# A change to a kernel

A Trainium2 kernel in Tile for eight cores. Each change is traced through the code before it is run; then its result is given, and at the end why.

## The inputs

From the reference program:

~~~python
kernel_name = 'mk_seq_preln_d1_jaxref_r8_77fbf1'
_drawn_inputs = setup_float32
def setup_float32(seed: int=0):
    np.random.seed(seed)
    _w = jnp.asarray
    def _L0_attn_setup():
        import jax, jax.numpy as jnp
        import numpy as np
        N_HEADS = 16
        key = jax.random.key(0)
        ks = jax.random.split(key, 9)
        B, S, D = (2, 256, 256)
        s = 0.02
        return {'X': jax.random.normal(ks[0], (B, S, D), jnp.float32), 'Wq': jax.random.normal(ks[1], (D, D), jnp.float32) * s, 'bq': jax.random.normal(ks[2], (D,), jnp.float32) * s, 'Wk': jax.random.normal(ks[3], (D, D), jnp.float32) * s, 'bk': jax.random.normal(ks[4], (D,), jnp.float32) * s, 'Wv': jax.random.normal(ks[5], (D, D), jnp.float32) * s, 'bv': jax.random.normal(ks[6], (D,), jnp.float32) * s, 'Wo': jax.random.normal(ks[7], (D, D), jnp.float32) * s, 'bo': jax.random.normal(ks[8], (D,), jnp.float32) * s}
    _L0_attn_in = _L0_attn_setup()
    def _L0_ffn_setup():
        import jax, jax.numpy as jnp
        import numpy as np
        K_TOP = 2
        key = jax.random.key(0)
        k0, k1, k2 = jax.random.split(key, 3)
        B, S, D, E, F = (4, 256, 256, 8, 256)
        x = jax.random.normal(k0, (B, S, D), dtype=jnp.float32)
        Wr = jax.random.normal(k1, (D, E), dtype=jnp.float32) * 0.02
        We = jax.random.normal(k2, (E, D, F), dtype=jnp.float32) * 0.02
        be = jnp.zeros((E, F), dtype=jnp.float32)
        return {'x': x, 'Wr': Wr, 'We': We, 'be': be}
    _L0_ffn_in = _L0_ffn_setup()
    _d = {'L0_attn_X': _L0_attn_in['X'], 'L0_attn_Wq': _L0_attn_in['Wq'], 'L0_attn_bq': _L0_attn_in['bq'], 'L0_attn_Wk': _L0_attn_in['Wk'], 'L0_attn_bk': _L0_attn_in['bk'], 'L0_attn_Wv': _L0_attn_in['Wv'], 'L0_attn_bv': _L0_attn_in['bv'], 'L0_attn_Wo': _L0_attn_in['Wo'], 'L0_attn_bo': _L0_attn_in['bo'], 'L0_ffn_Wr': _L0_ffn_in['Wr'], 'L0_ffn_We': _L0_ffn_in['We'], 'L0_ffn_be': _L0_ffn_in['be']}
    _x0 = _d['L0_attn_X']
    _d['L0_attn_X'] = jax.random.normal(jax.random.fold_in(jax.random.key(0), 1), (1, 2048, 256), dtype=_x0.dtype)
    del _x0
    return _d
def setup_float32(seed=0):
    import zlib
    import numpy as np
    out = dict(_drawn_inputs(seed))
    spreads = {'L0_ffn_be': (0.0, 0.1)}
    factors = {'L0_attn_Wq': 8.0,
     'L0_attn_bq': 8.0,
     'L0_attn_Wk': 8.0,
     'L0_attn_bk': 8.0,
     'L0_attn_Wv': 4.347,
     'L0_attn_bv': 2.722}
    for name, (base, spread) in spreads.items():
        noise = np.random.default_rng([zlib.crc32(name.encode()), seed]).standard_normal(out[name].shape)
        drawn = base * np.exp(spread * noise) if base else spread * noise
        out[name] = jnp.asarray(drawn.astype(out[name].dtype))
    for name, factor in factors.items():
        out[name] = (out[name] * factor).astype(out[name].dtype)
    return out
def setup_inputs():
    return {k: jnp.asarray(v).astype(jnp.bfloat16) for k, v in setup_float32(0).items()}
~~~

## The kernel

This version passes the check below.

~~~python
import math
from concourse import bass, mybir
from concourse.libnrt import CoreAddress, get_dma_mask_from_physical, logical_to_physical_core_id
F32 = mybir.dt.float32
BF16 = mybir.dt.bfloat16
F16 = mybir.dt.float16
I32 = mybir.dt.int32
ACT = mybir.ActivationFunctionType
ALU = mybir.AluOpType
S, D, H, DH, E = 2048, 256, 16, 16, 8
P = 128
EPS = 1e-5
NEG = -1.0e9
SHIFT = 45.0
DEN_LO, DEN_HI = 1.2e-32, 1.0e33
SAFE = P
def input_shard_spec():
    return {}
def kernel(tc, ins, outs):
    nc = tc.nc
    X = ins["L0_attn_X"][0]
    out = outs[0]
    Wq, Wk, Wv, Wo = (ins["L0_attn_W" + n][:] for n in "qkvo")
    bq, bv, bo = (ins["L0_attn_b" + n][:] for n in "qvo")
    Wr, We, be = (ins["L0_ffn_" + n][:] for n in ("Wr", "We", "be"))
    with (
        tc.sbuf_pool(name="const", bufs=1) as cp,
        tc.sbuf_pool(name="work", bufs=2) as wp,
        tc.psum_pool(name="sc", bufs=2) as scp,
        tc.psum_pool(name="oa", bufs=1) as oap,
        tc.psum_pool(name="wk", bufs=2) as wkp,
    ):
        with tc.manual_schedule():
            body(tc, nc, X, out, (Wq, Wk, Wv, Wo), (bq, bv, bo), (Wr, We, be), cp, wp, scp, oap, wkp)
def body(tc, nc, X, out, attn_w, attn_b, ffn, cp, wp, scp, oap, wkp):
    Wq, Wk, Wv, Wo = attn_w
    bq, bv, bo = attn_b
    Wr, We, be = ffn
    V, A, G, T, SP = nc.vector, nc.scalar, nc.gpsimd, nc.tensor, nc.sync
    A.preload_act_table_set("natural_log_exp_and_others")
    xq = [cp.tile([P, D], BF16, name=f"xq{t}") for t in range(2)]
    xk = [cp.tile([P, 4, D], BF16, name=f"xk{q}") for q in range(4)]
    w_sb = {n: cp.tile([P, 2, D], BF16, name=f"w{n}") for n in "qkvo"}
    bqc = cp.tile([P, 2], BF16, name="bqc")
    bvb = cp.tile([P, D], BF16, name="bvb")
    bo_z = cp.tile([P, D], BF16, name="bo_z")
    wr_sb = cp.tile([P, 2, E], BF16, name="wr_sb")
    we_sb = cp.tile([P, 2, E, D], BF16, name="we_sb")
    be_sb = cp.tile([E, D], BF16, name="be_sb")
    Xk = X.rearrange("(q j p) d -> q p j d", q=4, p=P)
    Xq = X.rearrange("(t p c) d -> c t p d", t=2, c=8)
    def wsrc(w):
        return w.rearrange("(a p) d -> p a d", p=P)
    A.dma_start(out=w_sb["q"][:], in_=wsrc(Wq))
    A.dma_start(out=xk[0][:, 0, :], in_=Xk[0][:, 0, :])
    A.dma_start(out=w_sb["k"][:], in_=wsrc(Wk))
    pid = SP.partition_id()
    SP.dma_start(out=xq[0][:], in_=Xq[bass.ds(pid, 1)][0, 0])
    SP.dma_start(out=bqc[:], in_=bq.rearrange("(a p) -> p a", p=P))
    SP.dma_start(out=xk[0][:, 1:4, :], in_=Xk[0][:, 1:4, :])
    SP.dma_start(out=w_sb["v"][:], in_=wsrc(Wv))
    SP.dma_start(out=xq[1][:], in_=Xq[bass.ds(pid, 1)][0, 1])
    SP.dma_start(out=bvb[:], in_=bv.partition_broadcast(P))
    SP.dma_start(out=xk[1][:], in_=Xk[1])
    SP.dma_start(out=w_sb["o"][:], in_=wsrc(Wo))
    SP.dma_start(out=xk[2][:], in_=Xk[2])
    SP.dma_start(out=xk[3][:], in_=Xk[3])
    SP.dma_start(out=wr_sb[:], in_=Wr.rearrange("(a p) e -> p a e", p=P))
    SP.dma_start(out=be_sb[:], in_=be)
    for a in range(2):
        SP.dma_start(out=we_sb[:, a], in_=We.rearrange("e (a p) f -> a p e f", p=P)[a])
    warm = cp.tile([P, 512], BF16, name="warm")
    G.memset(warm[:], 0.0)
    identf = cp.tile([P, P], F16, name="identf")
    identb = cp.tile([P, P], BF16, name="identb")
    for t in (identb, identf):
        G.memset(t[:], 0.0)
        G.affine_select(out=t[:], in_=t[:], compare_op=ALU.not_equal, fill=1.0, base=0,
                        pattern=[[-1, P]], channel_multiplier=1)
    epst = cp.tile([P, 1], F32, name="epst")
    G.memset(epst[:], EPS)
    hsel = cp.tile([P, 4, 1], F32, name="hsel")
    G.memset(hsel[:], 1.0)
    for half in range(2):
        sl = slice(64 * half, 64 * half + 64)
        G.affine_select(out=hsel[sl], in_=hsel[sl], compare_op=ALU.is_ge, fill=0.0, base=0,
                        pattern=[[-16, 4], [0, 1]], channel_multiplier=1)
        G.affine_select(out=hsel[sl], in_=hsel[sl], compare_op=ALU.is_ge, fill=0.0, base=15,
                        pattern=[[16, 4], [0, 1]], channel_multiplier=-1)
    bqf = cp.tile([P, 2], F32, name="bqf")
    W0 = P + 8
    mt = cp.tile([P, W0], F32, name="mt")
    kind = cp.tile([P, P], BF16, name="kind")
    qind = cp.tile([P, 4, 16], BF16, name="qind")
    G.memset(mt[:], 0.0)
    G.memset(qind[:], 0.0)
    for half in range(2):
        sl = slice(64 * half, 64 * half + 64)
        G.affine_select(out=mt[sl], in_=mt[sl], compare_op=ALU.is_ge, fill=NEG, base=7,
                        pattern=[[-1, W0]], channel_multiplier=8)
        G.affine_select(out=qind[sl], in_=qind[sl], compare_op=ALU.not_equal, fill=1.0, base=0,
                        pattern=[[0, 4], [-1, 16]], channel_multiplier=1)
    gpid = G.partition_id()
    G.tensor_copy(out=kind[:], in_=mt[:, bass.ds(7 - gpid, P)])
    G.tensor_copy(out=bqf[:], in_=bqc[:])
    vp = [cp.tile([P, 4, H, 32], BF16, name=f"vp{q}") for q in range(4)]
    iota8 = cp.tile([P, E], F32, name="iota8")
    row0 = cp.tile([P, P], BF16, name="row0")
    ones = cp.tile([P, 1], F16, name="ones")
    G.memset(ones[:], 1.0)
    ok = [cp.tile([P, 4, 4, 1], F16, name=f"ok{t}") for t in range(2)]
    flag = [cp.tile([1, 1], I32, name=f"flag{t}") for t in range(2)]
    wT = {n: cp.tile([P, 2, D], BF16, name=f"wT{n}") for n in "qkvo"}
    def transpose_w(n, eng, early=False):
        if early:
            ps = scp.tile([P, 2, 2, D], BF16, name="sc")[:, 0]
        else:
            ps = wkp.tile([P, 2, D], BF16, name="wk")[:]
        for a in range(2):
            for b in range(2):
                T.transpose(ps[:, b, a * P:(a + 1) * P], w_sb[n][:, a, b * P:(b + 1) * P], identb[:])
        evac(eng, wT[n][:], ps)
    def evac(eng, dst, src):
        if eng is A:
            A.copy(out=dst, in_=src)
        else:
            V.tensor_copy(out=dst, in_=src)
    def stats(*pairs):
        sts = [wp.tile([P, 6], F32, name="st1", bufs=8) for _ in pairs]
        for st, (_, src) in zip(sts, pairs):
            V.bn_stats(out=st[:], in_=src)
        for st, (dst, _) in zip(sts, pairs):
            V.bn_aggr(out=dst, in_=st[:])
    class Norm:
        def __init__(self, n, name):
            self.mv = cp.tile([P, n, 2], F32, name="mv" + name)
            self.r = cp.tile([P, n], F32, name="r" + name)
            self.nm = cp.tile([P, n], F32, name="n" + name)
        def nmr(self):
            G.tensor_tensor(out=self.nm[:], in0=self.mv[:, :, 0], in1=self.r[:], op=ALU.mult)
            G.tensor_scalar(out=self.nm[:], in0=self.nm[:], scalar1=-1.0, scalar2=None, op0=ALU.mult)
        def rstd(self):
            A.activation(self.r[:], self.mv[:, :, 1], ACT.Ln, bias=epst[:, 0:1])
            A.activation(self.r[:], self.r[:], ACT.Exp, scale=-0.5)
        def apply(self, eng, i, dst, src):
            if eng is G:
                G.tensor_scalar(out=dst, in0=src, scalar1=self.r[:, i:i + 1], scalar2=self.nm[:, i:i + 1],
                                op0=ALU.mult, op1=ALU.add)
            else:
                eng.tensor_scalar(out=dst, in0=src, scalar1=self.mv[:, i, 0:1], scalar2=self.r[:, i:i + 1],
                                  op0=ALU.subtract, op1=ALU.mult)
    n_first = Norm(2, "f")
    n_k1 = Norm(1, "k01")
    n_k0 = Norm(2, "k0")
    n_q1 = Norm(1, "q1")
    n_k = {q: Norm(4, f"k{q}") for q in (1, 2, 3)}
    xqh = [cp.tile([P, D], F16, name=f"xqh{t}") for t in range(2)]
    xqT = [cp.tile([P, 2, P], F16, name=f"xqT{t}") for t in range(2)]
    qz = [[cp.tile([P, 4, P], F16, name=f"qz{t}{ch}") for ch in range(2)] for t in range(2)]
    def q_T(t):
        ps = wkp.tile([P, 2, P], F16, name="wk")
        for b in range(2):
            T.transpose(ps[:, b, :], xqh[t][:, b * P:(b + 1) * P], identf[:])
        V.tensor_copy(out=xqT[t][:], in_=ps[:])
    def q_proj(t):
        ps = wkp.tile([P, 2, 1, P], F32, name="wk")
        for ch in range(2):
            for b in range(2):
                T.matmul(ps[:, ch, 0, :], lhsT=wT["q"][:, b, ch * P:(ch + 1) * P], rhs=xqT[t][:, b, :],
                         start=(b == 0), stop=(b == 1))
        return ps
    def q_pad(t, ch, ps):
        V.scalar_tensor_tensor(
            out=qz[t][ch][:], in0=ps[:, ch].to_broadcast([P, 4, P]), scalar=bqf[:, ch:ch + 1],
            in1=hsel[:].to_broadcast([P, 4, P]), op0=ALU.add, op1=ALU.mult)
    xh = [[cp.tile([P, D], F16, name=f"xh{j}") for j in range(4 * q, 4 * q + 4)] for q in range(4)]
    xT = [cp.tile([P, 2, 4 * P], F16, name=f"xT{q}") for q in range(4)]
    kT = [cp.tile([P, 2, 4 * P], F16, name=f"kT{q}") for q in range(4)]
    def key_T(q, lo, hi, eng=V):
        n = hi - lo
        ps = wkp.tile([P, 2, n * P], F16, name="wk")
        for i in range(n):
            for b in range(2):
                T.transpose(ps[:, b, i * P:(i + 1) * P], xh[q][lo + i][:, b * P:(b + 1) * P], identf[:])
        evac(eng, xT[q][:, :, lo * P:hi * P], ps[:])
    def key_k(q, ch, lo=0, hi=4, eng=V):
        chs = [ch] if ch is not None else [0, 1]
        n = hi - lo
        ps = wkp.tile([P, len(chs), n * P], F32, name="wk")
        for i, c in enumerate(chs):
            for b in range(2):
                T.matmul(ps[:, i], lhsT=wT["k"][:, b, c * P:(c + 1) * P], rhs=xT[q][:, b, lo * P:hi * P],
                         start=(b == 0), stop=(b == 1))
        evac(eng, kT[q][:, chs[0]:chs[-1] + 1, lo * P:hi * P], ps[:])
    def key_v(q, lo, hi):
        n = hi - lo
        ps = wkp.tile([P, n, H, DH], F32, name="wk")
        for i in range(n):
            for b in range(2):
                T.matmul(ps[:, i], lhsT=xT[q][:, b, (lo + i) * P:(lo + i + 1) * P], rhs=wT["v"][:, b, :],
                         start=(b == 0), stop=(b == 1))
        V.tensor_tensor(
            out=vp[q][:, lo:hi, :, 0:16], in0=ps[:],
            in1=bvb[:].rearrange("p (o h d) -> p o h d", o=1, d=DH).to_broadcast([P, n, H, DH]), op=ALU.add)
    def key_stats(q, lo=0, hi=4):
        stats(*[(n_k[q].mv[:, i, :], xk[q][:, i, :]) for i in range(lo, hi)])
    def key_norm(q):
        n_k[q].rstd()
        n_k[q].nmr()
        for i in range(4):
            n_k[q].apply(G, i, xh[q][i][:], xk[q][:, i, :])
    spin_ps = []
    def spin(n, width=512):
        ps = spin_ps[-1]
        for _ in range(n):
            T.matmul(ps[:, 0:width], lhsT=warm[:, 0:P], rhs=warm[:, 0:width], start=True, stop=True,
                     skip_group_check=True)
    spin_ps.append(oap.tile([P, 4, P], F32, name="oacc1")[:].rearrange("p a b -> p (a b)"))
    spin(5)
    stats((n_first.mv[:, 1, :], xk[0][:, 0, :]))
    transpose_w("q", A, True)
    transpose_w("k", A, True)
    stats((n_first.mv[:, 0, :], xq[0][:]))
    n_first.rstd()
    stats((n_k1.mv[:, 0, :], xk[0][:, 1, :]))
    n_k1.rstd()
    spin(2)
    n_first.apply(V, 0, xqh[0][:], xq[0][:])
    n_first.apply(V, 1, xh[0][0][:], xk[0][:, 0, :])
    n_k1.nmr()
    n_k1.apply(G, 0, xh[0][1][:], xk[0][:, 1, :])
    q_T(0)
    key_T(0, 0, 1, A)
    stats((n_k0.mv[:, 0, :], xk[0][:, 2, :]))
    spin(2)
    ps_q = q_proj(0)
    q_pad(0, 0, ps_q)
    key_k(0, None, 0, 1, A)
    key_T(0, 1, 2, A)
    spin(2)
    G.memset(vp[0][:, :, :, 16:32], 1.0)
    G.memset(bo_z[:], 0.0)
    G.memset(row0[:], 0.0)
    G.memset(row0[0:1, :], 1.0)
    SP.dma_start(out=bo_z[0:1, :], in_=bo.unsqueeze(0))
    for q in range(1, 4):
        G.memset(vp[q][:, :, :, 16:32], 1.0)
    mine = [cp.tile([P, D], BF16, name=f"mine{t}") for t in range(2)]
    every = [cp.tile([P, 7, D], BF16, name=f"every{t}") for t in range(2)]
    for t in range(2):
        G.memset(every[t][:], 0.0)
    ov = out[0].rearrange("(t p c) d -> t p c d", t=2, c=8)
    coll = tc.collective(replica_groups=[list(range(8))], shared_outs=[e[:] for e in every], sems=2)
    cc = coll.__enter__()
    def send(t):
        for arm in tc.SwitchCoreId([mybir.EngineType.Pool], n=128):
            rank = arm.logical % 8
            base = arm.logical - rank
            dst = logical_to_physical_core_id(base, arm.node_id_4)
            if rank:
                peer = CoreAddress.from_physical(dst)
                cc.remote_dma(
                    every[t][:, rank - 1, :], mine[t][:], remote_sem=cc.sems[t], pid=peer.pnc,
                    routing_id=peer.rid, dma_engine_mask=get_dma_mask_from_physical(arm.pa.phys, dst))
            else:
                cc.wait_entry_barrier(synchronizes=[every[t][:]])
                inc = 0
                for r in range(1, 8):
                    src = logical_to_physical_core_id(base + r, arm.node_id_4)
                    inc += get_dma_mask_from_physical(src, dst).bit_count()
                cc.wait_inc(cc.sems[t], inc, acquire=[every[t][:]])
    oacc = [oap.tile([P, 4, P], F32, name=f"oacc{t}") for t in range(2)]
    def head_of(g, m):
        return (g // 2) * 8 + 2 * m + (g % 2)
    def one(t, j):
        w = P - max(16 * j - P * t, 0)
        return [(t, j, w, (0, 1))] if w <= 64 else [(t, j, w, (0,)), (t, j, w, (1,))]
    def mix(*blocks):
        return [u for b in blocks for u in b]
    units = mix(*[one(0, j) for j in range(4)], *[one(1, j) for j in range(3)])
    for j, half in zip((4, 5, 6, 7), one(1, 3) + one(1, 4)):
        units += one(0, j) + [half]
    units += mix(*[one(1, j) for j in range(5, 10)])
    for j, half in zip((12, 13), one(1, 10)):
        units += one(1, j) + [half]
    units += mix(*[one(1, j) for j in (11, 14, 15)])
    n_u = len(units)
    ptiles = {}
    def scores(u):
        t, j, w, chs = units[u]
        q, jj = divmod(j, 4)
        diag = j >= 8 * t
        ps = scp.tile([P, 2, 512], F32, name="sc")
        for ci, ch in enumerate(chs):
            for rt in range(2):
                rows = slice(64 * rt, 64 * rt + 64)
                o = ps[:, rt, ci * 4 * w:(ci + 1) * 4 * w].rearrange("p (a w) -> p a w", w=w)
                T.matmul(o, lhsT=kT[q][rows, ch, jj * P:(jj + 1) * P], rhs=qz[t][ch][rows, :, P - w:P],
                         start=(ci == 0), stop=not diag, skip_group_check=True)
                if diag:
                    T.matmul(o[:, :, 0:16], lhsT=kind[rows, :], rhs=qind[rows, :, :],
                             start=False, stop=True, skip_group_check=True)
        units_ps[u] = ps
        if u >= 2:
            exps(u)
    units_ps = {}
    def exps(u):
        t, j, w, chs = units[u]
        ps = units_ps.pop(u)
        n = len(chs)
        pt = wp.tile([P, 2, 4 * n * w], BF16, name="pt", bufs=6)
        A.activation(pt[:], ps[:, :, 0:4 * n * w], ACT.Exp, scale=0.25, bias=-SHIFT)
        ptiles[u] = pt
    started = set()
    def pv(u):
        t, j, w, chs = units[u]
        q, jj = divmod(j, 4)
        pt = ptiles.pop(u)
        for ci, ch in enumerate(chs):
            for gi in range(2):
                for m in range(4):
                    rt, a = m // 2, 2 * (m % 2) + gi
                    key = (t, m)
                    lo = ci * 4 * w + a * w
                    T.matmul(oacc[t][32 * m:32 * m + 32, 2 * ch + gi, P - w:P],
                             lhsT=vp[q][:, jj, head_of(2 * ch + gi, m), :], rhs=pt[:, rt, lo:lo + w],
                             start=key not in started, stop=True, skip_group_check=True)
                    started.add(key)
    class Tail:
        def __init__(self, t, tag=""):
            self.t = t
            self.tag = tag
            mk = lambda shape, dt, name: cp.tile(shape, dt, name=f"{name}_{t}{tag}")
            self.oT = mk([P, 2, P], BF16, "oT")
            self.x2 = mk([P, D], F32, "x2")
            self.mv = mk([P, 2], F32, "mv")
            self.rs = mk([P, 1], F32, "rs")
            self.sd = mk([P, 1], F32, "sd")
            self.lnv = mk([P, 1], F32, "lnv")
            self.x2c = mk([P, D], F16, "x2c")
            self.x2T = mk([P, 2, P], F16, "x2T")
            self.mx = mk([P, 8], F32, "mx")
            self.sub = mk([P, E + 6], F32, "sub")
            self.top = mk([P, 8], F32, "top")
            self.rep = mk([P, E + 6], F32, "rep")
            G.memset(self.sub[:, E:E + 6], 1.0)
            G.memset(self.top[:, 2:8], 1.0)
            self.el = mk([P, E], F32, "el")
            self.num = mk([P, E], F32, "num")
            self.numS = mk([P, E], F16, "numS")
            self.den = mk([P, 1], F32, "den")
            self.rd = mk([P, 1], F32, "rd")
            self.gT = mk([E, P], F16, "gT")
        def norm(self, b0, b1, tr=None):
            t, n = self.t, b1 - b0
            given = tr is not None
            if not given:
                tr = cp.tile([P, 4, n, 32], F32, name=f"tr{t}{b0}")
            rec = cp.tile([P, 4, n, 1], F32, name=f"rec{t}{b0}{self.tag}")
            on = cp.tile([P, 2, n, 2, 16], BF16, name=f"on{t}{b0}{self.tag}")
            if given:
                pass
            elif n == 4:
                V.transpose(out=tr[:].rearrange("p g b r -> p (g b r)"),
                            in_=oacc[t][:].rearrange("p g q -> p (g q)"))
            else:
                V.transpose(out=tr[:].rearrange("p g b r -> p g (b r)"), in_=oacc[t][:, :, 32 * b0:32 * b1])
            V.reciprocal(out=rec[:], in_=tr[:, :, :, 16:17])
            self.tr = tr
            for gp in range(2):
                V.tensor_tensor(
                    out=on[:, gp].rearrange("p b g d -> p g b d"), in0=tr[:, 2 * gp:2 * gp + 2, :, 0:16],
                    in1=rec[:, 2 * gp:2 * gp + 2].to_broadcast([P, 2, n, 16]), op=ALU.mult)
            if n == 4:
                V.transpose(out=self.oT[:].rearrange("p g q -> p (g q)"),
                            in_=on[:].rearrange("p h b g d -> p (h b g d)"))
            else:
                V.transpose(out=self.oT[:, :, 32 * b0:32 * b1], in_=on[:].rearrange("p h b g d -> p h (b g d)"))
        def check(self, b0, b1):
            den = self.tr[:, :, :, 16:17]
            dst = ok[self.t][:, :, b0:b1]
            V.scalar_tensor_tensor(out=dst, in0=den, scalar=DEN_HI, in1=den, op0=ALU.min, op1=ALU.is_equal)
            V.scalar_tensor_tensor(out=dst, in0=den, scalar=DEN_LO, in1=dst, op0=ALU.is_ge, op1=ALU.mult)
        def pre_out(self, pool, name):
            self.psa_t = pool.tile([P, 4, P], F32, name=name)
            self.psa = self.psa_t[:].rearrange("p a b -> p (a b)")[:, 0:D]
            T.matmul(self.psa, lhsT=identb[:], rhs=xq[self.t][:], start=True, stop=False)
            T.matmul(self.psa, lhsT=row0[:], rhs=bo_z[:], start=False, stop=False)
        def proj(self):
            for gp in range(2):
                T.matmul(self.psa, lhsT=self.oT[:, gp, :], rhs=wT["o"][:, gp, :], start=False, stop=(gp == 1))
        def center(self, keep):
            src = self.psa
            stats((self.mv[:], src))
            V.tensor_scalar(out=self.x2c[:], in0=src, scalar1=self.mv[:, 0:1], scalar2=None, op0=ALU.subtract)
            if keep:
                self.keep()
        def keep(self):
            V.tensor_copy(out=self.x2[:], in_=self.psa)
        def rstd(self):
            A.activation(self.lnv[:], self.mv[:, 1:2], ACT.Ln, bias=epst[:, 0:1])
            A.activation(self.rs[:], self.lnv[:], ACT.Exp, scale=-0.5)
            A.activation(self.sd[:], self.lnv[:], ACT.Exp, scale=0.5)
        def xpose(self):
            ps = wkp.tile([P, 2, P], F16, name="wk")
            for b in range(2):
                T.transpose(ps[:, b, :], self.x2c[:, b * P:(b + 1) * P], identf[:])
            V.tensor_copy(out=self.x2T[:], in_=ps[:])
        def logits(self):
            self.psl = wkp.tile([P, E], F32, name="wk")
            for b in range(2):
                T.matmul(self.psl[:], lhsT=self.x2T[:, b, :], rhs=wr_sb[:, b, :],
                         start=(b == 0), stop=(b == 1))
        def route_a(self):
            V.max(out=self.mx[:], in_=self.psl[:])
            V.tensor_scalar(out=self.sub[:, 0:E], in0=self.psl[:], scalar1=self.mx[:, 0:1], scalar2=None,
                            op0=ALU.subtract)
            V.tensor_scalar(out=self.top[:, 0:2], in0=self.mx[:, 0:2], scalar1=self.mx[:, 0:1], scalar2=None,
                            op0=ALU.subtract)
            V.match_replace(out=self.rep[:], in_to_replace=self.top[:], in_values=self.sub[:], imm_value=2.0)
        def route_b(self):
            A.activation(self.el[:], self.sub[:, 0:E], ACT.Exp, scale=self.rs[:, 0:1])
        def route_c(self):
            V.scalar_tensor_tensor(out=self.num[:], in0=self.rep[:, 0:E], scalar=2.0, in1=self.el[:],
                                   op0=ALU.is_equal, op1=ALU.mult)
            G.tensor_tensor(out=self.numS[:], in0=self.num[:], in1=self.sd[:].to_broadcast([P, E]), op=ALU.mult)
        def route_d(self):
            V.tensor_reduce(out=self.den[:], in_=self.num[:], op=ALU.add, axis=mybir.AxisListType.X)
            V.reciprocal(out=self.rd[:], in_=self.den[:])
            V.tensor_tensor(out=self.rd[:], in0=self.rd[:], in1=self.rs[:], op=ALU.mult)
        def gate_T(self, eng=V):
            ps = wkp.tile([E, P], F16, name="wk")
            T.transpose(ps[:], self.numS[:], identf[:])
            evac(eng, self.gT[:], ps[:])
        def expert_mm(self, ep, ps):
            for b in range(2):
                T.matmul(ps, lhsT=self.x2T[:, b, :],
                         rhs=we_sb[:, b, 2 * ep:2 * ep + 2, :].rearrange("p e f -> p (e f)"),
                         start=(b == 0), stop=(b == 1))
        def bias_mm(self, ps, start=True):
            T.matmul(ps, lhsT=self.gT[:], rhs=be_sb[:], start=start, stop=True)
    tails = [Tail(0), Tail(1)]
    t0, t1 = tails
    def proj_of(tl):
        tl.pre_out(wkp, "wk")
        tl.proj()
        tl.center(True)
    def logits_of(tl):
        tl.logits()
        tl.route_a()
    def gates_of(tl):
        tl.route_b()
        tl.route_c()
        tl.route_d()
    def bias_of(tl):
        ps = wkp.tile([P, D], F32, name="wk")
        tl.bias_mm(ps[:])
        if tl.t and tl.tag:
            V.tensor_tensor(out=gsum[0], in0=ps[:], in1=tl.acc[:], op=ALU.add)
            V.tensor_copy(out=t1.rd[:], in_=tl.rd[:])
            V.tensor_copy(out=t1.x2[:], in_=tl.x2[:])
            return
        nxt = wp.tile([P, D], F32, name="acc")
        V.tensor_tensor(out=nxt[:], in0=ps[:], in1=tl.acc[:], op=ALU.add)
        V.scalar_tensor_tensor(out=mine[tl.t][:], in0=nxt[:], scalar=tl.rd[:, 0:1], in1=tl.x2[:],
                               op0=ALU.mult, op1=ALU.add)
    def expert_of(tl, ep):
        ps = wkp.tile([P, 2, D], F32, name="wk")
        tl.expert_mm(ep, ps[:].rearrange("p e f -> p (e f)"))
        for k in range(2):
            e = 2 * ep + k
            nxt = wp.tile([P, D], F32, name="acc")
            if e == 0:
                V.tensor_scalar(out=nxt[:], in0=ps[:, k, :], scalar1=tl.num[:, 0:1], scalar2=None, op0=ALU.mult)
            else:
                V.scalar_tensor_tensor(out=nxt[:], in0=ps[:, k, :], scalar=tl.num[:, e:e + 1], in1=tl.acc[:],
                                       op0=ALU.mult, op1=ALU.add)
            tl.acc = nxt
    def guard(t):
        ps = wkp.tile([1, 16], F32, name="wk")
        T.matmul(ps[:], lhsT=ones[:], rhs=ok[t][:].rearrange("p g b o -> p (g b o)"), start=True, stop=True)
        V.tensor_reduce(out=flag[t][:], in_=ps[:], op=ALU.min, axis=mybir.AxisListType.X)
    def exact(t):
        with tc.sbuf_pool(name=f"exact{t}", bufs=1) as xp:
            exact_body(t, xp)
    def exact_body(t, xp):
        wide = (t + 1) * 1024
        mtx = xp.tile([P, wide + 8], F32, name=f"mtx{t}")
        mask = xp.tile([P, wide], F32, name=f"mask{t}")
        G.memset(mtx[:], 0.0)
        G.affine_select(out=mtx[:], in_=mtx[:], compare_op=ALU.is_ge, fill=NEG, base=7 + 1024 * t,
                        pattern=[[-1, wide + 8]], channel_multiplier=8)
        G.tensor_copy(out=mask[:], in_=mtx[:, bass.ds(7 - gpid, wide)])
        qa = xp.tile([P, 2, 4, P], F16, name=f"qa{t}")
        for ch in range(2):
            G.tensor_copy(out=qa[:, ch], in_=qz[t][ch][:])
        tr = cp.tile([P, 4, 4, 32], F32, name=f"trx{t}")
        with tc.For_i(0, 2) as ch:
            with tc.For_i(0, 2) as gi:
                qs = xp.tile([P, 2, 1, P], F16, name=f"qs{t}")
                ks = xp.tile([P, 1, wide], F16, name=f"ks{t}")
                vs = xp.tile([P, wide // P, 1, 4, 1, 32], BF16, name=f"vs{t}")
                for i in range(2):
                    G.tensor_copy(out=qs[:, i], in_=qa[:, bass.ds(ch, 1), bass.ds(2 * i + gi, 1), :])
                for i in range(wide // 512):
                    G.tensor_copy(out=ks[:, :, 512 * i:512 * i + 512], in_=kT[i][:, bass.ds(ch, 1), :])
                    G.tensor_copy(
                        out=vs[:, 4 * i:4 * i + 4],
                        in_=vp[i][:].rearrange("p j (h m l) d -> p j h m l d", h=2, m=4)[
                            :, :, bass.ds(ch, 1), :, bass.ds(gi, 1), :])
                acc = oap.tile([P, 4, P], F32, name="oacc0")
                for m in range(4):
                    rt = m // 2
                    rows = slice(64 * rt, 64 * rt + 64)
                    sx = xp.tile([P, wide], F32, name=f"sx{t}")
                    for i in range(t + 1):
                        ps = scp.tile([P, 2, 512], F32, name="sc")
                        for k in range(2):
                            T.matmul(ps[:, k], lhsT=qs[rows, m % 2, 0, :],
                                     rhs=ks[rows, 0, 512 * (2 * i + k):512 * (2 * i + k + 1)], start=True, stop=True)
                        V.tensor_tensor(
                            out=sx[:, 1024 * i:1024 * i + 1024], in0=ps[:].rearrange("p a b -> p (a b)"),
                            in1=mask[:, 1024 * i:1024 * i + 1024], op=ALU.add)
                    top = xp.tile([P, 1], F32, name="topx")
                    V.tensor_reduce(out=top[:], in_=sx[:], op=ALU.max, axis=mybir.AxisListType.X)
                    V.tensor_scalar(out=top[:], in0=top[:], scalar1=-0.25, scalar2=None, op0=ALU.mult)
                    px = xp.tile([P, wide], BF16, name=f"px{t}")
                    A.activation(px[:], sx[:], ACT.Exp, scale=0.25, bias=top[:, 0:1])
                    for i in range(wide // 512):
                        ps = wkp.tile([P, 4, P], BF16, name="wk")
                        for k in range(4):
                            T.transpose(ps[:, k], px[:, 512 * i + P * k:512 * i + P * k + P], identb[:])
                        pT = xp.tile([P, 4, P], BF16, name="pTx")
                        V.tensor_copy(out=pT[:], in_=ps[:])
                        for k in range(4):
                            T.matmul(acc[32 * m:32 * m + 32, 0, :],
                                     lhsT=vs[:, 4 * i + k, 0, m, 0, :], rhs=pT[:, k],
                                     start=(i == 0 and k == 0), stop=True, skip_group_check=True)
                V.transpose(out=tr[:, bass.ds(2 * ch + gi, 1)].rearrange("p g b r -> p (g b r)"), in_=acc[:, 0, :])
        tl = Tail(t, "x")
        tl.norm(0, 4, tr)
        proj_of(tl)
        tl.rstd()
        tl.xpose()
        logits_of(tl)
        gates_of(tl)
        for ep in range(4):
            expert_of(tl, ep)
        tl.gate_T()
        bias_of(tl)
    five = (mybir.EngineType.SP, mybir.EngineType.PE, mybir.EngineType.DVE, mybir.EngineType.Activation, mybir.EngineType.Pool)
    safe_of = {}
    gsum = []
    def load_flag(t):
        safe_of[t] = nc.values_load(flag[t][:], engines=five, min_val=0, max_val=P)
    def fallback(t):
        safe = safe_of[t]
        with tc.If(safe >= SAFE, preferred_fallthrough_block=False) as is_safe:
            pass
        with is_safe.Else():
            exact(t)
    bg = {}
    def at(p, f, *a):
        bg.setdefault(p, []).append((f, a))
    def q1_proj():
        ps = q_proj(1)
        q_pad(1, 0, ps)
        q_pad(1, 1, ps)
    def q1_norm():
        n_q1.rstd()
        n_q1.apply(V, 0, xqh[1][:], xq[1][:])
    def quad_T(q):
        key_T(q, 0, 2)
        key_T(q, 2, 4)
    def t0_mid():
        t0.xpose()
        quad_T(3)
        logits_of(t0)
    for p, steps in {
        0: [(stats, (n_q1.mv[:, 0, :], xq[1][:])), (q1_norm,), (key_stats, 1, 0, 2)],
        1: [(q_T, 1), (key_v, 0, 2, 4), (key_stats, 1, 2, 4)],
        2: [(q1_proj,), (key_norm, 1)],
        3: [(transpose_w, "o", V), (quad_T, 1)],
        4: [(key_k, 1, 0), (key_stats, 2)],
        5: [(key_k, 1, 1), (key_norm, 2)],
        6: [(key_v, 1, 0, 2), (key_T, 2, 0, 2)],
        7: [(key_v, 1, 2, 4), (key_T, 2, 2, 4)],
        8: [(key_k, 2, 0), (key_stats, 3)],
        9: [(key_k, 2, 1), (key_norm, 3)],
        10: [(key_v, 2, 0, 2), (t0.norm, 0, 4), (t0.check, 0, 4)],
        11: [(key_v, 2, 2, 4), (proj_of, t0)],
        12: [(t0.rstd,), (t0_mid,)],
        13: [(key_k, 3, 0), (gates_of, t0), (expert_of, t0, 0)],
        14: [(key_k, 3, 1), (guard, 0)],
        15: [(key_v, 3, 0, 2), (expert_of, t0, 1)],
        16: [(key_v, 3, 2, 4), (expert_of, t0, 2)],
        17: [(t0.gate_T,), (expert_of, t0, 3), (bias_of, t0), (load_flag, 0)],
        18: [(t1.norm, 0, 3), (t1.check, 0, 3)],
    }.items():
        for f, *a in steps:
            at(p, f, *a)
    scores(0)
    stats((n_k0.mv[:, 1, :], xk[0][:, 3, :]))
    n_k0.rstd()
    exps(0)
    q_pad(0, 1, ps_q)
    key_k(0, None, 1, 2)
    spin(1)
    scores(1)
    exps(1)
    for i in (2, 3):
        n_k0.apply(V, i - 2, xh[0][i][:], xk[0][:, i, :])
    transpose_w("v", V)
    key_T(0, 2, 4)
    spin(1)
    scores(2)
    key_k(0, 0, 2, 4)
    key_k(0, 1, 2, 4)
    spin(1)
    scores(3)
    key_v(0, 0, 2)
    for p in range(n_u // 2):
        for u in (2 * p + 2, 2 * p + 3):
            if 4 <= u < n_u:
                scores(u)
        for u in ((), (0, 1), (2, 3), (4, 5), (6, 7, 8, 9))[p] if p < 5 else (2 * p, 2 * p + 1):
            pv(u)
        for f, a in bg.pop(p, []):
            f(*a)
    t1.norm(3, 4)
    fallback(0)
    t1.pre_out(oap, "oacc0")
    send(0)
    SP.dma_start(out=ov[0][:, 0:1], in_=mine[0][:].rearrange("p (o d) -> p o d", o=1))
    SP.dma_start(out=ov[0][:, 1:8], in_=every[0][:])
    spin_ps.append(wkp.tile([P, 512], F32, name="wk")[:])
    spin(6)
    t1.proj()
    t1.center(True)
    t1.check(3, 4)
    spin(3)
    t1.rstd()
    t1.xpose()
    t1.logits()
    pse = []
    for half in range(2):
        ps = scp.tile([P, 2, 512], F32, name="sc")
        pse.append(ps[:].rearrange("p a (e f) -> p (a e) f", f=D))
        for k in range(2):
            t1.expert_mm(2 * half + k, ps[:, k])
    guard(1)
    t1.route_a()
    t1.route_b()
    t1.route_c()
    gsum.append(oap.tile([P, 4, P], F32, name="oacc1")[:].rearrange("p a b -> p (a b)")[:, 0:D])
    tmp = [cp.tile([P, D], BF16, name=f"tmp{e}") for e in range(E)]
    t1.gate_T(A)
    t1.bias_mm(gsum[0])
    load_flag(1)
    for e in range(4):
        V.tensor_scalar(out=tmp[e][:], in0=pse[0][:, e, :], scalar1=t1.num[:, e:e + 1], scalar2=None,
                        op0=ALU.mult)
        A.activation(tmp[4 + e][:], pse[1][:, e, :], ACT.Copy, scale=t1.num[:, 4 + e:5 + e])
        for k in (e, 4 + e):
            T.matmul(gsum[0], lhsT=identb[:], rhs=tmp[k][:], start=False, stop=(k == 7), skip_group_check=True)
    t1.route_d()
    fallback(1)
    V.scalar_tensor_tensor(out=mine[1][:], in0=gsum[0], scalar=t1.rd[:, 0:1], in1=t1.x2[:],
                           op0=ALU.mult, op1=ALU.add)
    send(1)
    coll.__exit__(None, None, None)
    SP.dma_start(out=ov[1][:, 0:1], in_=mine[1][:].rearrange("p (o d) -> p o d", o=1))
    SP.dma_start(out=ov[1][:, 1:8], in_=every[1][:])
~~~

## The check

Each version is built for the chip and then run in the instruction-level simulator with its race detector on. The run must end, and the outputs must be finite and agree with the reference within bounds. A version can fail by a data race, a semaphore race, a deadlock, NaN or inf, wrong values, a read of memory that it has not written, or a refusal by the build. The simulator fills memory that was never written with NaN and refuses most reads of bytes that still belong to an earlier tile. Tile gives a tile its slot at its first write; tiles of one tag take their slots in the order in which the code first writes them, while other ready work may be reordered; a deadlock over slots is found when the kernel is built. The race detector takes semaphore waits and drains, with what follows from them, as order. Queue order serves between TensorE's matmuls and transposes, except in the row-tile case below; on another engine it does not order a compute instruction's write after an earlier compute instruction's read, whatever the distance. It also counts as data races, when nothing orders them, two engines on one PSUM bank and 32-partition quadrant, reads included; two matmuls from different row tiles of one tiling mode into one bank and quadrant; and two Pool instructions in which different Q7 cores both read or both write the same 16 partitions, the cores being counted from each operand's start partition. A wait on an engine's compute instruction covers its earlier compute instructions. Most reads of SBUF or PSUM bytes last written under another tensor's name are refused, padding included.

## Change 1, to the kernel above

~~~diff
--- before.py
+++ after.py
@@ -78,11 +78,14 @@
         G.affine_select(out=t[:], in_=t[:], compare_op=ALU.not_equal, fill=1.0, base=0,
                         pattern=[[-1, P]], channel_multiplier=1)
     epst = cp.tile([P, 1], F32, name="epst")
-    G.memset(epst[:], EPS)
+    mhalf = cp.tile([P, 1], F32, name="mhalf")
+    half = cp.tile([P, 1], F32, name="half")
+    for tile, value in ((epst, EPS), (mhalf, -0.5), (half, 0.5)):
+        G.memset(tile[:], value)
     hsel = cp.tile([P, 4, 1], F32, name="hsel")
     G.memset(hsel[:], 1.0)
-    for half in range(2):
-        sl = slice(64 * half, 64 * half + 64)
+    for h in range(2):
+        sl = slice(64 * h, 64 * h + 64)
         G.affine_select(out=hsel[sl], in_=hsel[sl], compare_op=ALU.is_ge, fill=0.0, base=0,
                         pattern=[[-16, 4], [0, 1]], channel_multiplier=1)
         G.affine_select(out=hsel[sl], in_=hsel[sl], compare_op=ALU.is_ge, fill=0.0, base=15,
@@ -94,8 +97,8 @@
     qind = cp.tile([P, 4, 16], BF16, name="qind")
     G.memset(mt[:], 0.0)
     G.memset(qind[:], 0.0)
-    for half in range(2):
-        sl = slice(64 * half, 64 * half + 64)
+    for h in range(2):
+        sl = slice(64 * h, 64 * h + 64)
         G.affine_select(out=mt[sl], in_=mt[sl], compare_op=ALU.is_ge, fill=NEG, base=7,
                         pattern=[[-1, W0]], channel_multiplier=8)
         G.affine_select(out=qind[sl], in_=qind[sl], compare_op=ALU.not_equal, fill=1.0, base=0,
@@ -139,9 +142,14 @@
         def nmr(self):
             G.tensor_tensor(out=self.nm[:], in0=self.mv[:, :, 0], in1=self.r[:], op=ALU.mult)
             G.tensor_scalar(out=self.nm[:], in0=self.nm[:], scalar1=-1.0, scalar2=None, op0=ALU.mult)
-        def rstd(self):
-            A.activation(self.r[:], self.mv[:, :, 1], ACT.Ln, bias=epst[:, 0:1])
-            A.activation(self.r[:], self.r[:], ACT.Exp, scale=-0.5)
+        def rstd(self, eng=G):
+            if eng is G:
+                n = self.mv.shape[1]
+                G.tensor_scalar(out=self.r[:], in0=self.mv[:, :, 1], scalar1=EPS, scalar2=None, op0=ALU.add)
+                G.tensor_tensor(out=self.r[:], in0=self.r[:], in1=mhalf[:].to_broadcast([P, n]), op=ALU.pow)
+            else:
+                A.activation(self.r[:], self.mv[:, :, 1], ACT.Ln, bias=epst[:, 0:1])
+                A.activation(self.r[:], self.r[:], ACT.Exp, scale=-0.5)
         def apply(self, eng, i, dst, src):
             if eng is G:
                 G.tensor_scalar(out=dst, in0=src, scalar1=self.r[:, i:i + 1], scalar2=self.nm[:, i:i + 1],
@@ -205,7 +213,7 @@
     def key_stats(q, lo=0, hi=4):
         stats(*[(n_k[q].mv[:, i, :], xk[q][:, i, :]) for i in range(lo, hi)])
     def key_norm(q):
-        n_k[q].rstd()
+        n_k[q].rstd(G)
         n_k[q].nmr()
         for i in range(4):
             n_k[q].apply(G, i, xh[q][i][:], xk[q][:, i, :])
@@ -221,9 +229,9 @@
     transpose_w("q", A, True)
     transpose_w("k", A, True)
     stats((n_first.mv[:, 0, :], xq[0][:]))
-    n_first.rstd()
+    n_first.rstd(A)
     stats((n_k1.mv[:, 0, :], xk[0][:, 1, :]))
-    n_k1.rstd()
+    n_k1.rstd(A)
     spin(2)
     n_first.apply(V, 0, xqh[0][:], xq[0][:])
     n_first.apply(V, 1, xh[0][0][:], xk[0][:, 0, :])
@@ -278,11 +286,11 @@
     def mix(*blocks):
         return [u for b in blocks for u in b]
     units = mix(*[one(0, j) for j in range(4)], *[one(1, j) for j in range(3)])
-    for j, half in zip((4, 5, 6, 7), one(1, 3) + one(1, 4)):
-        units += one(0, j) + [half]
+    for j, u in zip((4, 5, 6, 7), one(1, 3) + one(1, 4)):
+        units += one(0, j) + [u]
     units += mix(*[one(1, j) for j in range(5, 10)])
-    for j, half in zip((12, 13), one(1, 10)):
-        units += one(1, j) + [half]
+    for j, u in zip((12, 13), one(1, 10)):
+        units += one(1, j) + [u]
     units += mix(*[one(1, j) for j in (11, 14, 15)])
     n_u = len(units)
     ptiles = {}
@@ -336,7 +344,7 @@
             self.mv = mk([P, 2], F32, "mv")
             self.rs = mk([P, 1], F32, "rs")
             self.sd = mk([P, 1], F32, "sd")
-            self.lnv = mk([P, 1], F32, "lnv")
+            self.ve = mk([P, 1], F32, "ve")
             self.x2c = mk([P, D], F16, "x2c")
             self.x2T = mk([P, 2, P], F16, "x2T")
             self.mx = mk([P, 8], F32, "mx")
@@ -398,9 +406,9 @@
         def keep(self):
             V.tensor_copy(out=self.x2[:], in_=self.psa)
         def rstd(self):
-            A.activation(self.lnv[:], self.mv[:, 1:2], ACT.Ln, bias=epst[:, 0:1])
-            A.activation(self.rs[:], self.lnv[:], ACT.Exp, scale=-0.5)
-            A.activation(self.sd[:], self.lnv[:], ACT.Exp, scale=0.5)
+            G.tensor_scalar(out=self.ve[:], in0=self.mv[:, 1:2], scalar1=EPS, scalar2=None, op0=ALU.add)
+            for out, power in ((self.rs, mhalf), (self.sd, half)):
+                G.tensor_tensor(out=out[:], in0=self.ve[:], in1=power[:], op=ALU.pow)
         def xpose(self):
             ps = wkp.tile([P, 2, P], F16, name="wk")
             for b in range(2):
@@ -508,7 +516,7 @@
                         out=vs[:, 4 * i:4 * i + 4],
                         in_=vp[i][:].rearrange("p j (h m l) d -> p j h m l d", h=2, m=4)[
                             :, :, bass.ds(ch, 1), :, bass.ds(gi, 1), :])
-                acc = oap.tile([P, 4, P], F32, name="oacc0")
+                acc = oap.tile([P, 4, P], F32, name=f"oacc{1 - t}")
                 for m in range(4):
                     rt = m // 2
                     rows = slice(64 * rt, 64 * rt + 64)
@@ -627,14 +635,16 @@
             pv(u)
         for f, a in bg.pop(p, []):
             f(*a)
+    t1.pre_out(oap, "oacc0")
+    spin_ps.append(wkp.tile([P, 512], F32, name="wk")[:])
     t1.norm(3, 4)
+    spin(4)
     fallback(0)
-    t1.pre_out(oap, "oacc0")
     send(0)
     SP.dma_start(out=ov[0][:, 0:1], in_=mine[0][:].rearrange("p (o d) -> p o d", o=1))
     SP.dma_start(out=ov[0][:, 1:8], in_=every[0][:])
     spin_ps.append(wkp.tile([P, 512], F32, name="wk")[:])
-    spin(6)
+    spin(1)
     t1.proj()
     t1.center(True)
     t1.check(3, 4)
@@ -643,11 +653,11 @@
     t1.xpose()
     t1.logits()
     pse = []
-    for half in range(2):
+    for h in range(2):
         ps = scp.tile([P, 2, 512], F32, name="sc")
         pse.append(ps[:].rearrange("p a (e f) -> p (a e) f", f=D))
         for k in range(2):
-            t1.expert_mm(2 * half + k, ps[:, k])
+            t1.expert_mm(2 * h + k, ps[:, k])
     guard(1)
     t1.route_a()
     t1.route_b()
~~~

### Trace

1. Hunks, in order.
 - Constants: `epst` is filled in a loop, and two new [P,1] F32 tiles `mhalf` and `half` are added to `cp`. Two loops rename `half` to `h`.
 - `Norm.rstd(eng=G)`: Pool add and pow by default, the old Ln/Exp with `A`.
 - `key_norm` passes G; `n_first` and `n_k1` pass A; `n_k0` and `n_q1` take the default.
 - Unit loops rename `half` to `u`.
 - `Tail`: `lnv` becomes `ve`, and `rstd` becomes three Pool instructions.
 - `exact_body`: the `acc` tag becomes `oacc{1 - t}`.
 - End of the main loop: `t1.pre_out(oap, "oacc0")` moves ahead of `t1.norm(3, 4)` and `fallback(0)`; a `wk` spin tile and `spin(4)` are added; the later `spin(6)` becomes `spin(1)`.
 - The `pse` loop renames `half` to `h`.

2. Does any Python name collide? `Tail.rstd` reads `half` from the enclosing body when it is called, so a surviving loop variable `half` would turn the tile into an integer or a tuple. The old body bound `half` in five places: the hsel loop, the mt/qind loop, two zips over units, and the pse loop. All five are renamed in the diff. `h` otherwise appears only inside rearrange strings. Later loops that need `u` rebind it, and `scores`, `exps` and `pv` take it as a parameter. In `for out, power in (...)`, `out` is local to the method, so the body's `out` is untouched, and `ov` is formed from that one. `tile` as a loop variable does not affect `cp.tile`, an attribute. No remaining line reads `lnv`. The names hold.

3. Who writes the new bytes first? `for tile, value in ((epst, EPS), (mhalf, -0.5), (half, 0.5)): G.memset(tile[:], value)` fills all 128 partitions of each tile before any rstd is traced. `ve` is written in full by `G.tensor_scalar(out=self.ve[:], ...)` before both pow reads. `rs` and `sd` are [P,1] and fully written. There is no unwritten read here.

4. Are the Pool operands legal? `self.mv` is a `cp` tile, in SBUF, in both classes, so GpSimd's lack of PSUM access, which the Trainium skill states, is not met. `bn_aggr` on V writes mv, and Tile orders that against the Pool read. In `Norm.rstd`, `mv[:, :, 1]` is [128, n] with step 2. For `n_k0`, n=2; for `n_q1`, n=1; for `n_k[1]`, n=4. `self.mv.shape[1]` gives n for a tile made as [P, n, 2]. `mhalf[:].to_broadcast([P, n])` has the form of `self.sd[:].to_broadcast([P, E])`, already a Pool `tensor_tensor` operand in `route_c`, so shapes match. All dtypes are F32, so no low-precision accumulation arises.

5. Is `ALU.pow` accepted on Pool in a `tensor_tensor`? The Trainium skill does not say which ALU operations that engine takes. Nothing printed refuses it, but this stays the main uncertainty about the build. The change feeds the exponent as a tensor rather than as a scalar.

6. Are the values right? (var+eps)^-0.5 equals exp(-0.5·ln(var+eps)); `sd` is the +0.5 power. Variance is nonnegative and EPS is 1e-5, so the base is positive and pow yields no NaN. Consumers are `apply`, `nmr`, `route_b`, `route_c` and `route_d`, with unchanged meanings. Values agree to rounding.

7. Does Pool race with itself? The in-place pow has `r` as in0 and out, with identical access patterns. All operands start at partition 0 over 128 partitions, so core k touches only 16k..16k+15 in each of the instructions. add→pow→nmr are read-after-write on one engine within the same core's partitions, and Tile tracks these accesses. The two pows in `Tail.rstd` write different tiles. No cross-core overlap appears.

8. Could moving rstd to Pool form a cross-core cycle? `t1.rstd()` now sits on the Pool queue after `send(0)`. On rank 0 that queue waits in `cc.wait_inc` for seven peers. Each peer's `send(0)` needs its own `mine[0]` and the collective's entry barrier, and all of that precedes rank 0's wait. Nothing a peer must do for `send(0)` depends on rank 0's later `t1.rstd`. Rank 0 merely stalls, then proceeds.

9. Is oacc0 free at the moved `pre_out`? The bufs=1 slot belongs to `oacc[0]`. Unit counts: 8 for t=0 j=0..3, 6 for t=1 j=0..2, then four pairs, reaching 22. The last t=0 unit is index 20, its pv at p=10. `t0.norm` follows in the same p=10 and is the last reader of `oacc[0]`; `t0.check` reads `self.tr` in SBUF. So by the end of the loop (40 units, p up to 19) the release depends only on earlier instructions, and psa can take the slot.

10. Now psa holds oacc0 across `fallback(0)`: would exact(0) then wait for ever on that slot? `name=f"oacc{1 - t}"` with t=0 gives oacc1. The owner there is `oacc[1]`: its final pv is units 38, 39 at p=19, and its final read is the V transpose in `t1.norm(3, 4)`, written before `fallback(0)`. `t1.check(3, 4)`, which comes later, reads `self.tr` and `ok[1]`, not `oacc[1]`. So oacc1 is released before exact(0) first writes it. No cycle.

11. What follows on each tag? oacc1: spin tile, `oacc[1]`, exact(0)'s acc, then gsum. The acc's last reader is `V.transpose(... in_=acc[:, 0, :])` inside the Else, so gsum gets the slot after it. oacc0: `oacc[0]`, psa, exact(1)'s acc. The last psa reads are in `t1.center(True)` (stats, the subtraction and `keep`), well before `fallback(1)`. Meanwhile gsum is live in oacc1, and exact(1) writes `gsum[0]` from `bias_of`; its acc at t=1 is oacc0, so the two stay apart.

12. Does psa's partial sum survive until `t1.proj()`? It was opened with `start=True, stop=False`. Between lie spins in `wk` banks and, if taken, exact(0) in sc, wk and oacc1. The skill confines a `first_mm` clear to the bank written, so oacc0's bits remain set and `proj` accumulates. exact's own Tail uses `pre_out(wkp, "wk")`, with its own `psa`.

13. Spin tiles: `wk` has two slots. Earlier wk tiles end with `bias_of(t0)` at p=17, read on V. The first spin tile is written by `spin(4)` and read by none, so it frees after those matmuls. After the fallback a second tile is appended, and `spin(1)` and `spin(3)` use `spin_ps[-1]`, the new one. `xpose` and `logits` then take wk slots after these. A spin reads only `warm`, memset at the start. All spin and pre_out matmuls use 128 rows, so no differing row tiles share a bank. PSUM stays at 4+2+2=8 banks.

14. Weighing: no fault was found. The riskiest access is exact(0)'s acc in oacc1, closed by `t1.norm(3, 4)` standing before `fallback(0)`, with `psa` safe in oacc0. The residual doubt is the build's view of Pool pow. The forecast is a pass.

Verdict before the run: it passes the check (chance of passing: 84 in 100).

### Result

The version passed the check.

## Why change 1 passed

A near version deadlocked:

~~~text
concourse.bass_interp.DeadlockException: Deadlock detected!
Tile wk_1460 (needed by I-1401, BassTileConditionalBlock from kernel.py::566) is waiting for a slot of tag 'wk' (without tag= or offset=, a tile's tag is its name) of pool 'wk' (bufs=2); only 1 of that tag's slots is held (by wk_1388), but this control-flow block can't start until as many are free as its body uses.
If the tiles on a line above must be live at the same time, raise bufs= for their tag or give some of them another tag.
Core 0, ins I-1672, BassTileSwitchBlock from kernel.py::264 deadlocked waiting for instruction I-1670, InstTensorScalarPtr from kernel.py::473 to complete in instruction I-1672
[cut]
~~~

From that version to this one:

~~~diff
--- before.py
+++ after.py
@@ -644,4 +644,5 @@
     SP.dma_start(out=ov[0][:, 0:1], in_=mine[0][:].rearrange("p (o d) -> p o d", o=1))
     SP.dma_start(out=ov[0][:, 1:8], in_=every[0][:])
+    spin_ps.append(wkp.tile([P, 512], F32, name="wk")[:])
     spin(1)
     t1.proj()
~~~

The place most easily broken is a PSUM slot held across `fallback(0)`. Its Else body, `exact(0)`, takes `wk` tiles from a pool with `bufs=2`. The rule comes from the message: a control-flow block "can't start until as many are free as its body uses".

Here a `wk` tile is appended to `spin_ps` before `t1.norm(3, 4)`, and `spin(4)` writes it. `spin` takes `spin_ps[-1]`. After the fallback `spin_ps.append(wkp.tile([P, 512], F32, name="wk")[:])` gives `spin(1)` and the later `spin(3)` a fresh tile, so the first has no user beyond `spin(4)` and its slot is free before the block.

The near version lacks only that second append. Its `spin(1)` and `spin(3)` write the first tile again, so that tile lives across the block while its last users stand behind it. The message shows one slot held, by `wk_1388` (that spin tile, since no other `wk` tile is written before the block and used after it), and `wk_1460`, needed by the conditional block I-1401, waiting. The wait of the switch block I-1672 on I-1670 is likely a consequence.

The accumulator that does stay alive across the block, `psa` in `oacc0`, does not run into the same rule, because `name=f"oacc{1 - t}"` sends the body's `acc` to `oacc1`, last read by `t1.norm(3, 4)`. Keeping `oacc0` there was not run.

The trace in hindsight. The forecast was right. Step 13 decided it: the first spin tile "frees after those matmuls", and the later spins use the appended tile. Step 10 closed the `oacc` side. Neither states the rule that the block needs its body's slots free before it starts.

Step 8 is false: "On rank 0 that queue waits in `cc.wait_inc`" and "Rank 0 merely stalls". By default `cc.wait_inc` executes nothing and holds no engine; later accesses to `every[t]` wait. Its conclusion that no cycle forms stands. Step 2 is wrong in a detail: `h` also appears as the keyword `h=2` of a `rearrange` call, but that reads no variable, so the names still hold.

The counts of 40 units, index 20 at p=10, and 8 banks recount correctly. The pass settles step 5's open guess that the build accepts `ALU.pow` in a Pool `tensor_tensor`, and the values check; it settles nothing about a chip.

To carry over. When a change lets a PSUM tile be used both before and after a conditional block whose body does not use that tile, check that the tile's last use precedes the block, or that the block's body takes a different tag or leaves enough slots, since the block can't start until as many of the tag's slots are free as its body uses.
